# A change to a kernel

A Trainium2 kernel in Tile for eight cores. Each change is traced through the code before it is run; then its result is given, and at the end why.

## The inputs

From the reference program:

~~~python
kernel_name = 'mk_vit_tower_d1_tok_img1024_r4_5c4c7e'
~~~

The reference program's inputs, by name, type and shape, before any split over the cores:

~~~text
x: bfloat16 [64, 3, 224, 224]
L0_tok_W: bfloat16 [768, 256]
L0_attn_Wq_down: bfloat16 [256, 1024]
L0_attn_Wk_down: bfloat16 [256, 1024]
L0_attn_Wv_down: bfloat16 [256, 1024]
L0_attn_Wq_up_c: bfloat16 [64, 8]
L0_attn_Wq_up_e: bfloat16 [64, 8]
L0_attn_Wk_up_c: bfloat16 [64, 8]
L0_attn_Wk_up_e: bfloat16 [64, 8]
L0_attn_Wv_up: bfloat16 [64, 16]
L0_attn_Wc: bfloat16 [256, 256]
L0_ffn_w1: bfloat16 [1024, 256]
L0_ffn_b1: bfloat16 [1024]
L0_ffn_w2: bfloat16 [256, 1024]
L0_ffn_b2: bfloat16 [256]
~~~

## The kernel

This version passes the check below.

~~~python
from contextlib import ExitStack
import numpy as np
import ml_dtypes
import concourse.bass as bass
from concourse import mybir
from concourse.replica_groups import get_cc_xor_peer_info
BF = mybir.dt.bfloat16
FH = mybir.dt.float16
F32 = mybir.dt.float32
ACTF = mybir.ActivationFunctionType
ALU = mybir.AluOpType
AX = mybir.AxisListType
T = 196
NI = 8
PAIR = 2 * T
NG = NI // 2
LAG = 7
NTOK = NI * T
TT = 112
EPS = 1e-5
SHIFT = 24.0
M_MAX = 3.0e4
L_HI = float(np.exp(80.0))
L_LO = float(np.exp(-74.0))
def input_shard_spec():
    return {"x": (("core_a", "core_b", "hbm"), None, None, None)}
def _constants():
    bf = ml_dtypes.bfloat16
    ident = np.eye(128, dtype=np.float32)
    q = np.arange(128)[:, None]
    k = np.arange(128)[None, :]
    mask = np.where(k > q, -1e30, 0.0).astype(np.float32)
    mask4 = np.tile(mask, (1, 4))
    sel = np.zeros((128, 4, 128), np.float32)
    for g in range(4):
        for t in range(4):
            sel[32 * g + t, t, :] = -1.0
    gm = np.zeros((128, 128), np.float32)
    for g in range(4):
        b = 32 * g
        for d in range(8):
            gm[b + d, b + d] = 1.0
            for src in (8, 16):
                for dst in (8, 16):
                    gm[b + src + d, b + dst + d] = 1.0
    ones = np.full((128, 128), 1.0 / 256, np.float32)
    cen = np.zeros((128, 2, 256), np.float32)
    for c in range(2):
        for p in range(128):
            cen[p, c, :] = -1.0 / 256
            cen[p, c, c * 128 + p] += 1.0
    gneg = np.zeros((128, 128), np.float32)
    for g in range(4):
        gneg[32 * g : 32 * g + 32, 32 * g + 24] = -0.5
    bfc = np.concatenate([ident, mask4, ones, cen.reshape(128, -1), gneg], axis=1).astype(bf)
    fhc = np.concatenate([sel.reshape(128, -1), gm, ident], axis=1).astype(np.float16)
    inv = 1.0 / 10000.0 ** (np.arange(0, 8, 2, dtype=np.float32) / 8)
    fr = np.arange(T, dtype=np.float32)[:, None] * inv[None, :]
    emb = np.concatenate([fr, fr], axis=-1).T
    slot = np.concatenate([np.ones((8, T)), np.cos(emb), np.sin(emb), np.zeros((8, T))], axis=0)
    row24 = (np.arange(128) % 32 == 24).astype(np.float32)[:, None]
    tab = np.concatenate([np.tile(np.tile(slot, (4, 1)), (1, 2)), row24], axis=1).astype(np.float32)
    return bfc, fhc, tab
def kernel(tc, ins, outs):
    nc = tc.nc
    out = outs[0]
    x = ins["x"]
    bfc_np, fhc_np, tab_np = _constants()
    fhc_d = nc.inline_tensor(fhc_np, name="fhc")
    bfc_d = nc.inline_tensor(bfc_np, name="bfc")
    tab_d = nc.inline_tensor(tab_np, name="ropetab")
    with (
        tc.tile_pool(name="const", bufs=1) as cp,
        tc.tile_pool(name="wk", bufs=2) as wk,
        tc.tile_pool(name="dram", bufs=1, space=bass.MemoryType.DRAM) as dp,
        tc.tile_pool(name="mm", bufs=4, space=bass.MemoryType.PSUM) as mm,
        tc.tile_pool(name="sps", bufs=2, space=bass.MemoryType.PSUM) as sps,
    ):
        su_cm = tc.tile_pool(name="setup", bufs=1)
        su = su_cm.__enter__()
        nc.scalar.preload_act_table_set("natural_log_exp_and_others")
        xs = []
        def load_x(g, engs):
            t = su.tile([96, 14, 224], BF, name="xs", bufs=2)
            for k in range(6):
                engs[k % len(engs)].dma_start(
                    out=t[16 * k : 16 * k + 16],
                    in_=x[2 * g + k // 3, k % 3].rearrange("(py i) w -> i py w", i=16),
                )
            xs.append(t)
        hsc = [dp.tile([96, 3136], BF, name=f"scr{g}") for g in range(NG)]
        xtok = []
        wd = {}
        def permute_x(g):
            xp = su.tile([96, 3136], BF, name="xp", bufs=2)
            xpv = xp[:].rearrange("p (j py px) -> p j py px", j=16, py=14)
            xsv = xs[g][:].rearrange("p py (px j) -> p j py px", j=16)
            if g == 0:
                nc.vector.tensor_copy(xpv[:, :, 0:9], xsv[:, :, 0:9])
                nc.scalar.copy(xpv[:, :, 9:14], xsv[:, :, 9:14])
            else:
                for j in range(0, 16, 8):
                    nc.vector.tensor_copy(xpv[:, j : j + 8], xsv[:, j : j + 8])
            nc.sync.dma_start(out=hsc[g][:], in_=xp[:])
            if g == 0:
                load_wd("v", nc.sync)
            t = su.tile([98, 4, 768], BF, name="xtok", bufs=2)
            nc.sync.dma_start(
                out=t[:], in_=hsc[g][:].rearrange("p f -> (p f)").rearrange("(a p f) -> p a f", a=4, f=768)
            )
            xtok.append(t)
        ET = mybir.EngineType
        order = ExitStack()
        order.enter_context(tc.manual_schedule(engines={ET.PE, ET.Activation, ET.DVE, ET.Pool, ET.SP}))
        load_x(0, (nc.sync, nc.scalar))
        bfc = cp.tile([128, bfc_np.shape[1]], BF, name="bfc")
        nc.scalar.dma_start(out=bfc[:], in_=bfc_d[:])
        ident = bfc[:, 0:128]
        mask4 = bfc[:, 128:640]
        ones = bfc[:, 640:768]
        cen = bfc[:, 768:1280].rearrange("p (c f) -> p c f", c=2)
        gneg = bfc[:, 1280:1408]
        us = su.tile([128, 48], BF, name="us")
        uo = 0
        uoff = {}
        for n in ("q_up_c", "q_up_e", "k_up_c", "k_up_e", "v_up"):
            w = ins[f"L0_attn_W{n}"]
            d = w.shape[1]
            uoff[n] = uo
            nc.gpsimd.dma_start(out=us[:, uo : uo + d], in_=w[:, :].unsqueeze(0).to_broadcast([2, 64, d]))
            uo += d
        def load_wd(n, eng):
            wd[n] = su.tile([128, 2, 1024], BF, name=f"wd{n}")
            eng.dma_start(out=wd[n][:], in_=ins[f"L0_attn_W{n}_down"].rearrange("(k p) h -> p k h", p=128))
        load_wd("q", nc.scalar)
        permute_x(0)
        load_wd("k", nc.scalar)
        wtok = cp.tile([128, 6, 256], BF, name="wtok")
        nc.scalar.dma_start(out=wtok[:], in_=ins["L0_tok_W"].rearrange("(k p) h -> p k h", p=128))
        fhc = cp.tile([128, fhc_np.shape[1]], FH, name="fhc")
        nc.scalar.dma_start(out=fhc[:], in_=fhc_d[:])
        sel = fhc[:, 0:512].rearrange("p (t k) -> p t k", t=4)
        gmat = fhc[:, 512:640]
        identh = fhc[:, 640:768]
        tabt = cp.tile([128, PAIR + 1], F32, name="tab")
        nc.scalar.dma_start(out=tabt[:], in_=tab_d[:])
        tab = tabt[:, 0:PAIR]
        kone = tabt[:, PAIR : PAIR + 1]
        load_x(1, (nc.sync,))
        wc = cp.tile([128, 2, 256], BF, name="wc")
        w1n = su.tile([128, 8, 256], BF, name="w1n")
        w2n = su.tile([128, 2, 1024], BF, name="w2n")
        b1b = cp.tile([128, 8], BF, name="b1b")
        b1 = cp.tile([128, 8], F32, name="b1")
        b2 = cp.tile([128, 256], BF, name="b2")
        def late_loads():
            load_x(2, (nc.sync,))
            permute_x(1)
            load_x(3, (nc.sync,))
            nc.sync.dma_start(out=wc[:], in_=ins["L0_attn_Wc"].rearrange("(k p) h -> p k h", p=128))
            nc.sync.dma_start(out=w1n[:], in_=ins["L0_ffn_w1"].rearrange("(k p) d -> p k d", p=128))
            nc.sync.dma_start(out=w2n[:], in_=ins["L0_ffn_w2"].rearrange("(k p) h -> p k h", p=128))
            with nc.allow_non_contiguous_dma(reason="small bias"):
                nc.sync.dma_start(out=b1b[:], in_=ins["L0_ffn_b1"].rearrange("(k p) -> p k", p=128))
            nc.sync.dma_start(out=b2[:], in_=ins["L0_ffn_b2"].rearrange("(o d) -> o d", o=1).to_broadcast([128, 256]))
        u = {}
        for n in "qk":
            ut = cp.tile([128, 64], BF, name=f"u{n}")
            nc.gpsimd.memset(ut[:], 0.0)
            c0, e0 = uoff[f"{n}_up_c"], uoff[f"{n}_up_e"]
            for hh in range(2):
                rows = slice(64 * hh, 64 * hh + 64)
                o = 32 * hh
                nc.gpsimd.tensor_copy(ut[rows, o : o + 8], us[rows, c0 : c0 + 8])
                nc.gpsimd.tensor_copy(ut[rows, o + 8 : o + 16], us[rows, e0 : e0 + 8])
                e = us[rows, e0 : e0 + 8].rearrange("p (i two) -> p i two", two=2)
                r = ut[rows, o + 16 : o + 24].rearrange("p (i two) -> p i two", two=2)
                nc.gpsimd.tensor_scalar(r[:, :, 0], e[:, :, 1], -1.0, None, ALU.mult)
                nc.gpsimd.tensor_copy(r[:, :, 1], e[:, :, 0])
            u[n] = ut
        ut = cp.tile([128, 32], BF, name="uv")
        nc.gpsimd.memset(ut[:], 0.0)
        for hh in range(2):
            rows = slice(64 * hh, 64 * hh + 64)
            nc.gpsimd.tensor_copy(ut[rows, 16 * hh : 16 * hh + 16], us[rows, uoff["v_up"] : uoff["v_up"] + 16])
        u["v"] = ut
        eps = cp.tile([128, 1], F32, name="eps")
        nc.gpsimd.memset(eps[:], EPS)
        nshift = cp.tile([128, 1], F32, name="nshift")
        nc.gpsimd.memset(nshift[:], -SHIFT)
        onec = cp.tile([128, 1], F32, name="onec")
        nc.gpsimd.memset(onec[:], 1.0)
        vaug = [cp.tile([128, 2, 16, 17], BF, name=f"vaug{i}") for i in range(NI)]
        for i in range(NI):
            nc.gpsimd.memset(vaug[i][:, :, :, 16], 1.0)
        rcall = cp.tile([128, NG, 2, 2, 16], F32, name="rcall")
        nc.gpsimd.memset(rcall[:], 1.0)
        qas = [cp.tile([128, 4, PAIR], FH, name=f"qa{g}") for g in range(NG)]
        kas = [cp.tile([128, 4, PAIR], FH, name=f"ka{g}") for g in range(NG)]
        hts = [cp.tile([128, 2, PAIR], BF, name=f"ht{g}") for g in range(NG)]
        h1t = cp.tile([128, 2, NTOK], BF, name="h1t")
        z2t = cp.tile([128, 2, NTOK], BF, name="z2t")
        wf = {}
        for n, width in (("q", 64), ("k", 64), ("v", 32)):
            wdt = su.tile([128, 8, 256], BF, name="wdt", bufs=2)
            for i in range(2):
                ps = mm.tile([128, 8, 128], BF, name="mmt", tag="mm")
                for j in range(8):
                    nc.tensor.transpose(ps[:, j, :], wd[n][:, i, j * 128 : (j + 1) * 128], ident)
                (nc.scalar.copy if i else nc.vector.tensor_copy)(wdt[:, :, i * 128 : (i + 1) * 128], ps[:])
            wf[n] = cp.tile([128, 2, 8 * width], FH, name=f"wf{n}")
            for i in range(2):
                ps = mm.tile([128, 512], F32, name="mmt", tag="mm")
                for j in range(8):
                    nc.tensor.matmul(
                        ps[:, j * width : (j + 1) * width],
                        wdt[:, j, i * 128 : (i + 1) * 128],
                        u[n][:],
                        start=True,
                        stop=True,
                    )
                nc.scalar.activation(
                    wf[n][:, i, :], ps[:, 0 : 8 * width], ACTF.Copy, scale=0.25 if n == "q" else 1.0
                )
        w1t = cp.tile([128, 2, 1024], BF, name="w1t")
        w2t = cp.tile([128, 8, 256], BF, name="w2t")
        alpha1 = cp.tile([128, 8], F32, name="alpha1")
        alpha2 = cp.tile([128, 2], F32, name="alpha2")
        def binarize():
            nc.gpsimd.tensor_copy(b1[:], b1b[:])
            nc.vector.tensor_reduce(alpha1[:], w1n[:], AX.X, ALU.add, apply_absolute_value=True)
            nc.vector.tensor_scalar(alpha1[:], alpha1[:], 1.0 / 256, None, ALU.mult)
            yield
            nc.vector.tensor_reduce(alpha2[:], w2n[:], AX.X, ALU.add, apply_absolute_value=True)
            nc.vector.tensor_scalar(alpha2[:], alpha2[:], 1.0 / 1024, None, ALU.mult)
            yield
            s1 = su.tile([128, 8, 256], BF, name="s1")
            nc.scalar.activation(s1[:], w1n[:], ACTF.Sign)
            s2 = su.tile([128, 2, 1024], BF, name="s2")
            nc.scalar.activation(s2[:], w2n[:], ACTF.Sign)
            yield
            for i in range(2):
                nc.vector.tensor_scalar(s2[:, i, :], s2[:, i, :], alpha2[:, i : i + 1], None, ALU.mult)
            for i in range(2):
                yield
                ps = mm.tile([128, 8, 128], BF, name="mmt", tag="mm")
                for j in range(8):
                    nc.tensor.transpose(ps[:, j, :], s1[:, j, i * 128 : (i + 1) * 128], ident)
                nc.vector.tensor_copy(w1t[:, i, :], ps[:].rearrange("p j f -> p (j f)"))
                ps = mm.tile([128, 8, 128], BF, name="mmt", tag="mm")
                for j in range(8):
                    nc.tensor.transpose(ps[:, j, :], s2[:, i, j * 128 : (j + 1) * 128], ident)
                nc.vector.tensor_copy(w2t[:, :, i * 128 : (i + 1) * 128], ps[:])
        def layernorm(src, n, zdst):
            hc = []
            sq = wk.tile([128, 2, PAIR], BF, name="sq", bufs=2)
            for m in range(2):
                ps = mm.tile([128, 512], F32, name="mmt", tag="mm")
                for c in range(2):
                    nc.tensor.matmul(
                        ps[:, 0:n], cen[:, c, m * 128 : (m + 1) * 128], src(c), start=(c == 0), stop=(c == 1)
                    )
                nc.scalar.activation(sq[:, m, 0:n], ps[:, 0:n], ACTF.Square)
                hc.append(ps)
            yield
            var = mm.tile([128, 512], F32, name="mmt", tag="mm")
            for m in range(2):
                nc.tensor.matmul(var[:, 0:n], ones, sq[:, m, 0:n], start=(m == 0), stop=(m == 1))
            rstd = wk.tile([128, PAIR], F32, name="rstd", bufs=2)
            nc.scalar.activation(rstd[:, 0:n], var[:, 0:n], ACTF.Ln, bias=eps[:])
            nc.scalar.activation(rstd[:, 0:n], rstd[:, 0:n], ACTF.Exp, scale=-0.5)
            for m in range(2):
                nc.vector.tensor_tensor(zdst[:, m, 0:n], hc[m][:, 0:n], rstd[:, 0:n], op=ALU.mult)
        def front(g):
            qa, ka, ht = qas[g], kas[g], hts[g]
            xt = wk.tile([128, 6, PAIR], BF, name="xt", bufs=1)
            for fp in range(3):
                yield
                ps = mm.tile([128, 2, PAIR], BF, name="mmt", tag="mm")
                for f2 in range(2):
                    f = 2 * fp + f2
                    for a in range(4):
                        nc.tensor.transpose(
                            ps[:, f2, a * 98 : (a + 1) * 98],
                            xtok[g][:, a, f * 128 : (f + 1) * 128],
                            ident[0:98, 0:98],
                        )
                (nc.vector.tensor_copy if fp == 1 else nc.scalar.copy)(xt[:, 2 * fp : 2 * fp + 2, :], ps[:])
            for m in range(2):
                yield
                ps = mm.tile([128, 512], F32, name="mmt", tag="mm")
                for f in range(6):
                    nc.tensor.matmul(
                        ps[:, 0:PAIR], wtok[:, f, m * 128 : (m + 1) * 128], xt[:, f, :], start=(f == 0), stop=(f == 5)
                    )
                nc.scalar.copy(ht[:, m, :], ps[:, 0:PAIR])
            zt = wk.tile([128, 2, PAIR], FH, name="zt", bufs=2)
            yield
            yield from layernorm(lambda c: ht[:, c, :], PAIR, zt)
            kt = wk.tile([128, 4, PAIR], FH, name="kt", bufs=2)
            def kq(t):
                ps = sps.tile([128, 2, 512], F32, name="s", tag="s")
                for i, n in enumerate("kq"):
                    for c in range(2):
                        nc.tensor.matmul(
                            ps[:, i, 0:PAIR], wf[n][:, c, t * 128 : (t + 1) * 128], zt[:, c, :], start=(c == 0), stop=(c == 1)
                        )
                for i, dst in enumerate((kt, qa)):
                    nc.vector.tensor_tensor(dst[:, t, :], ps[:, i, 0:PAIR], tab, op=ALU.mult)
            prs = {}
            def gsum(t):
                ps = mm.tile([128, 512], F32, name="mmt", tag="mm")
                nc.tensor.matmul(ps[:, 0:PAIR], gmat, kt[:, t, :], start=True, stop=True)
                nc.scalar.activation(ka[:, t, :], ps[:, 0:PAIR], ACTF.Identity, bias=kone)
                tmp = wk.tile([128, PAIR], BF, name="tmp", bufs=2)
                prs[t] = wk.tile([128, PAIR], BF, name="pr", bufs=4)
                if t % 2:
                    nc.gpsimd.tensor_tensor(tmp[:], qa[:, t, :], ka[:, t, :], op=ALU.add)
                    nc.gpsimd.tensor_tensor(prs[t][:], tmp[:], qa[:, t, :], op=ALU.mult)
                else:
                    nc.vector.tensor_tensor(tmp[:], qa[:, t, :], ka[:, t, :], op=ALU.add)
                    nc.vector.tensor_tensor(prs[t][:], tmp[:], qa[:, t, :], op=ALU.mult)
            def mrow(t):
                ps = mm.tile([128, 512], F32, name="mmt", tag="mm")
                nc.tensor.matmul(ps[:, 0:PAIR], gneg, prs[t][:], start=True, stop=True)
                nc.vector.scalar_tensor_tensor(
                    qa[:, t, :], ps[:, 0:PAIR], -M_MAX, qa[:, t, :], op0=ALU.max, op1=ALU.add
                )
            def vproj(im):
                va = vaug[2 * g + im]
                o = im * T
                ps = mm.tile([128, 2, 256], F32, name="mmt", tag="mm")
                for kk, (k0, kn) in enumerate(((0, 128), (128, 68))):
                    for c in range(2):
                        nc.tensor.matmul(
                            ps[0:kn, kk, :], zt[:, c, o + k0 : o + k0 + kn], wf["v"][:, c, :], start=(c == 0), stop=(c == 1)
                        )
                    nc.scalar.copy(va[0:kn, kk, :, 0:16], ps[0:kn, kk, :].rearrange("p (h d) -> p h d", h=16))
            yield
            kq(0)
            yield
            kq(1)
            gsum(0)
            yield
            kq(2)
            gsum(1)
            yield
            kq(3)
            mrow(0)
            yield
            gsum(2)
            vproj(0)
            yield
            gsum(3)
            mrow(1)
            yield
            vproj(1)
            mrow(2)
            yield
            mrow(3)
            yield
        def row_max(g, im):
            qa, ka, o = qas[g], kas[g], im * T
            mr = wk.tile([128, 2, 4, 32], FH, name="mr", bufs=1)
            nc.gpsimd.memset(mr[:], 0.0)
            for gp in range(2):
                s = sps.tile([128, 2, 512], F32, name="s", tag="s")
                for a in range(2):
                    nc.tensor.matmul(s[:, a, :], ident, mask4, start=True, stop=False, skip_group_check=True)
                for t in range(4):
                    for a in range(2):
                        r = slice(32 * (2 * gp + a), 32 * (2 * gp + a) + 32)
                        nc.tensor.matmul(
                            s[:, a, t * 128 : (t + 1) * 128], qa[r, t, o : o + 128], ka[r, t, o : o + 128],
                            start=False, stop=True, skip_group_check=True,
                        )
                nc.vector.reduce_max(
                    mr[:, 0, 2 * gp : 2 * gp + 2, 0:4], s[:].rearrange("p a (t k) -> p a t k", t=4), axis=AX.X
                )
                for tp in range(2):
                    s = sps.tile([128, 2, 512], F32, name="s", tag="s")
                    for t2 in range(2):
                        t = 2 * tp + t2
                        for a in range(2):
                            r = slice(32 * (2 * gp + a), 32 * (2 * gp + a) + 32)
                            nc.tensor.matmul(
                                s[0:68, a, t2 * T : (t2 + 1) * T], qa[r, t, o + 128 : o + T], ka[r, t, o : o + T],
                                start=(t2 == 0), stop=False, skip_group_check=True,
                            )
                    for a in range(2):
                        nc.tensor.matmul(
                            s[0:68, a, 0 : 2 * T].rearrange("p (t k) -> p t k", t=2)[:, :, 128:T],
                            ident[0:68, 0:68],
                            mask4[0:68].rearrange("p (t k) -> p t k", t=4)[:, 0:2, 0:68],
                            start=False, stop=True, skip_group_check=True,
                        )
                    nc.vector.reduce_max(
                        mr[0:68, 1, 2 * gp : 2 * gp + 2, 2 * tp : 2 * tp + 2],
                        s[0:68, :, 0 : 2 * T].rearrange("p a (t k) -> p a t k", t=2),
                        axis=AX.X,
                    )
            mt = wk.tile([128, T], FH, name="mt", bufs=1)
            ps = mm.tile([128, 1024], FH, name="mmt", tag="mm")
            nc.tensor.transpose(ps[:, 0:128], mr[:, 0].rearrange("p g t -> p (g t)"), identh)
            nc.tensor.transpose(ps[:, 128:T], mr[0:68, 1].rearrange("p g t -> p (g t)"), identh[0:68, 0:68])
            nc.vector.tensor_copy(mt[:], ps[:, 0:T])
            return mt
        def attend(g, im, yt, exact):
            qa, ka, va, o = qas[g], kas[g], vaug[2 * g + im], im * T
            if exact:
                mt = row_max(g, im)
            bias = {} if exact else {"bias": nshift[:]}
            p0 = wk.tile([128, 2, 2, 2, 2, T], BF, name="p0", bufs=2)
            p1 = wk.tile([128, 2, 2, 4, 68], BF, name="p1", bufs=2)
            def scores(kn, k0, gp, ts, width, pv, n):
                s = sps.tile([128, 2, 512], F32, name="s", tag="s")
                for i, t in enumerate(ts):
                    rs = [slice(32 * (2 * gp + a), 32 * (2 * gp + a) + 32) for a in range(2)]
                    for a in range(2):
                        nc.tensor.matmul(
                            s[0:kn, a, i * width : (i + 1) * width], ka[rs[a], t, o + k0 : o + k0 + kn],
                            qa[rs[a], t, o + k0 : o + T], start=(i == 0), stop=not exact, skip_group_check=True,
                        )
                    for a in range(2 if exact else 0):
                        nc.tensor.matmul(
                            s[0:kn, a, i * width : (i + 1) * width], sel[rs[a], t, 0:kn], mt[rs[a], k0:T],
                            start=False, stop=True, skip_group_check=True,
                        )
                kw = dict(bias)
                if kw:
                    kw["bias"] = nshift[0:kn]
                nc.scalar.activation(
                    pv, s[0:kn, :, 0 : len(ts) * width].rearrange("p a (t k) -> p a t k", t=len(ts)), ACTF.Exp, **kw
                )
                pm = pv.rearrange("p a t k -> p (a t) k")[:, :, 0:kn]
                nc.gpsimd.affine_select(
                    pm, pm, pattern=[[0, 2 * len(ts)], [1, kn]], compare_op=ALU.is_ge, fill=0.0, base=0,
                    channel_multiplier=-1,
                )
            for gp in range(2):
                for tp in range(2):
                    scores(128, 0, gp, (2 * tp, 2 * tp + 1), T, p0[:, gp, tp], 4)
                    yield
                scores(68, 128, gp, (0, 1, 2, 3), 68, p1[0:68, gp], 8)
                yield
            yb = wk.tile([128, 2, 256], BF, name="yb", bufs=2)
            for qt, (q0, qn) in enumerate(((0, 128), (128, 68))):
                if qt:
                    yield
                ps = mm.tile([128, 512], F32, name="mmt", tag="mm")
                yv = ps[:, 0:272].rearrange("p (h d) -> p h d", d=17)
                for h in range(16):
                    if h and h % (8 >> qt) == 0:
                        yield
                    t, gr = h // 4, h % 4
                    pk0 = p0[:, gr // 2, t // 2, gr % 2, t % 2, q0 : q0 + qn]
                    nc.tensor.matmul(yv[0:qn, h, :], pk0, va[:, 0, h, :], start=True, stop=(qt == 0), skip_group_check=True)
                    if qt == 1:
                        nc.tensor.matmul(
                            yv[0:qn, h, :], p1[0:68, gr // 2, gr % 2, t, :], va[0:68, 1, h, :], start=False, stop=True, skip_group_check=True
                        )
                rc = rcall[0:qn, g, im, qt, :]
                nc.vector.reciprocal(rc, yv[0:qn, :, 16])
                nc.vector.tensor_tensor(
                    yb[0:qn, qt, :].rearrange("p (h d) -> p h d", h=16),
                    yv[0:qn, :, 0:16],
                    rc.unsqueeze(2).to_broadcast([qn, 16, 16]),
                    op=ALU.mult,
                )
            yield
            ps = mm.tile([128, 2, 512], BF, name="mmt", tag="mm")
            for c in range(2):
                nc.tensor.transpose(ps[:, c, 0:128], yb[:, 0, c * 128 : (c + 1) * 128], ident)
                nc.tensor.transpose(ps[:, c, 128:T], yb[0:68, 1, c * 128 : (c + 1) * 128], ident[0:68, 0:68])
            nc.scalar.copy(yt[:, :, o : o + T], ps[:, :, 0:T])
        def post(g, yt):
            gs = slice(g * PAIR, (g + 1) * PAIR)
            for m in range(2):
                if m:
                    yield
                ps = mm.tile([128, 512], F32, name="mmt", tag="mm")
                for c in range(2):
                    nc.tensor.matmul(
                        ps[:, 0:PAIR], wc[:, c, m * 128 : (m + 1) * 128], yt[:, c, :], start=(c == 0), stop=(c == 1)
                    )
                nc.vector.tensor_tensor(h1t[:, m, gs], ps[:, 0:PAIR], hts[g][:, m, :], op=ALU.add)
            yield
            yield from layernorm(lambda c: h1t[:, c, gs], PAIR, z2t[:, :, gs])
            yield
        def run(gen, n=None):
            for _ in range(1000 if n is None else n):
                if next(gen, run) is run:
                    return False
            return True
        def chain(*gens):
            for gen in gens:
                yield from gen
        def nothing():
            yield
        def steps(gen, n):
            for _ in range(n):
                run(gen, 1)
                yield
        bz = binarize()
        def xload(g):
            permute_x(g)
            yield
        ps = mm.tile([128, 512], F32, name="mmt", tag="mm")
        for _ in range(14):
            nc.tensor.matmul(ps[:], ident, mask4, start=True, stop=True)
        fronts = [front(g) for g in range(NG)]
        for slot in range(LAG * (NG - 1) + 24):
            if slot == 4:
                late_loads()
            for g in range(2, NG):
                if slot == LAG * (g - 2) + 9:
                    run(xload(g))
            for g in range(NG):
                if slot >= LAG * g:
                    run(fronts[g], 1)
        for g in range(NG):
            run(fronts[g])
        side = nothing()
        tail = None
        yts = [wk.tile([128, 2, PAIR], BF, name="yt", bufs=4) for g in range(NG)]
        for i in range(NI):
            g, im = divmod(i, 2)
            att = attend(g, im, yts[g], False)
            extra = []
            if im == 0 and g > 0:
                extra.append(post(g - 1, yts[g - 1]))
            if g == 0 or im == 1:
                extra.append(steps(bz, 2))
            run(att, 1)
            run(side, 1)
            for k in range(5):
                run(att, 1)
                if tail is not None:
                    run(tail, 1)
                run(side, 1)
            if tail is not None:
                run(tail)
            run(side)
            side = chain(*extra)
            tail = att
        run(side)
        run(bz)
        run(tail)
        run(post(NG - 1, yts[NG - 1]))
        order.close()
        okt = wk.tile([128, NG * 64], F32, name="okt", bufs=1)
        okl = wk.tile([128, NG * 64], F32, name="okl", bufs=1)
        rcf = rcall[:].rearrange("p g i q h -> p (g i q h)")
        nc.vector.tensor_scalar(okt[:], rcf, 1.0 / L_HI, None, ALU.is_ge)
        nc.vector.tensor_scalar(okl[:], rcf, 1.0 / L_LO, None, ALU.is_le)
        nc.vector.tensor_tensor(okt[:], okt[:], okl[:], op=ALU.mult)
        okm = wk.tile([128, 1], F32, name="okm", bufs=1)
        nc.vector.tensor_reduce(okm[:], okt[:], AX.X, ALU.min)
        okp = mm.tile([128, 512], F32, name="mmt", tag="mm")
        nc.tensor.matmul(okp[0:1, 0:1], onec[:], okm[:], start=True, stop=True)
        oki = wk.tile([1, 1], mybir.dt.int32, name="oki", bufs=1)
        nc.vector.tensor_copy(oki[:], okp[0:1, 0:1])
        good = nc.values_load(oki[0:1, 0:1], min_val=0, max_val=128)
        with tc.If(good < 128):
            for g in range(NG):
                yt = wk.tile([128, 2, PAIR], BF, name="yt", bufs=4)
                for im in range(2):
                    run(attend(g, im, yt, True))
                run(post(g, yt))
        su_cm.__exit__(None, None, None)
        fp_cm = tc.tile_pool(name="ffn", bufs=1)
        fp = fp_cm.__enter__()
        NA = NTOK // TT
        pieces = [(0, 4), (4, 8), (8, 12), (12, 14)]
        every = [fp.tile([TT, 8, b - a, 256], BF, name=f"every{i}") for i, (a, b) in enumerate(pieces)]
        mine = [fp.tile([TT, b - a, 256], BF, name=f"mine{i}") for i, (a, b) in enumerate(pieces)]
        for i, e in enumerate(every):
            (nc.gpsimd if i % 2 else nc.vector).memset(e[:], 0.0)
        ov = out.rearrange("b t d -> (b t) d").rearrange("(r s) d -> r s d", r=8)
        with tc.collective(
            replica_groups=[list(range(8))], shared_outs=[e[:] for e in every], sems=len(pieces)
        ) as cc:
            for pi, (a0, a1) in enumerate(pieces):
                f0, n = a0 * TT, (a1 - a0) * TT
                gt = fp.tile([128, 8, 448], BF, name="gt", bufs=1)
                for j in range(8):
                    ps = mm.tile([128, 512], F32, name="mmt", tag="mm")
                    for c in range(2):
                        nc.tensor.matmul(
                            ps[:, 0:n], w1t[:, c, j * 128 : (j + 1) * 128], z2t[:, c, f0 : f0 + n], start=(c == 0), stop=(c == 1)
                        )
                    nc.scalar.activation(
                        gt[:, j, 0:n], ps[:, 0:n], ACTF.Gelu, bias=b1[:, j : j + 1], scale=alpha1[:, j : j + 1]
                    )
                na = a1 - a0
                gv = gt[:, :, 0:n].rearrange("p j (s a) -> p j s a", a=na)
                hv = h1t[:, :, f0 : f0 + n].rearrange("p c (s a) -> p c s a", a=na)
                for a in range(na):
                    ps = mm.tile([128, 512], F32, name="mmt", tag="mm")
                    for c in range(2):
                        nc.tensor.matmul(
                            ps[0:TT, c * 128 : (c + 1) * 128],
                            hv[:, c, :, a],
                            ident,
                            start=(c == 0),
                            stop=False,
                            skip_group_check=True,
                        )
                    for j in range(8):
                        nc.tensor.matmul(
                            ps[0:TT, 0:256], gv[:, j, :, a], w2t[:, j, :], start=False, stop=(j == 7), skip_group_check=True
                        )
                    nc.vector.tensor_tensor(mine[pi][:, a, :], ps[0:TT, 0:256], b2[0:TT, :], op=ALU.add)
                for arm in tc.SwitchCoreId([mybir.EngineType.Pool], n=128):
                    r = arm.logical % 8
                    if r:
                        to = get_cc_xor_peer_info(arm.logical, r)
                        cc.remote_dma(
                            every[pi][:, r], mine[pi][:], remote_sem=cc.sems[pi],
                            pid=to.peer_pid, routing_id=to.peer_routing_id, dma_engine_mask=to.peer_dma_mask,
                        )
                    else:
                        if pi == 0:
                            cc.wait_entry_barrier(synchronizes=[e[:] for e in every])
                        total = sum(get_cc_xor_peer_info(arm.logical + k, k).peer_dma_mask.bit_count() for k in range(1, 8))
                        cc.wait_inc(cc.sems[pi], total, acquire=[every[pi][:]])
                nc.sync.dma_start(
                    out=ov[0, f0 : f0 + n].rearrange("(p a) d -> p (a d)", p=TT),
                    in_=mine[pi][:].rearrange("p a d -> p (a d)"),
                )
                for lo, hi in ((1, 4), (4, 8)):
                    nc.sync.dma_start(
                        out=ov[lo:hi, f0 : f0 + n].rearrange("r (p a) d -> p r (a d)", p=TT),
                        in_=every[pi][:, lo:hi].rearrange("p r a d -> p r (a d)"),
                    )
        fp_cm.__exit__(None, None, None)
~~~

## The check

Each version is built for the chip and then run in the instruction-level simulator with its race detector on. The run must end, and the outputs must be finite and agree with the reference within bounds. A version can fail by a data race, a semaphore race, a deadlock, NaN or inf, wrong values, a read of memory that it has not written, or a refusal by the build. The simulator fills memory that was never written with NaN and refuses most reads of bytes that still belong to an earlier tile. Tile gives a tile its slot at its first write; tiles of one tag take their slots in the order in which the code first writes them, while other ready work may be reordered; a deadlock over slots is found when the kernel is built. The race detector takes semaphore waits and drains, with what follows from them, as order. Queue order serves between TensorE's matmuls and transposes, except in the row-tile case below; on another engine it does not order a compute instruction's write after an earlier compute instruction's read, whatever the distance. It also counts as data races, when nothing orders them, two engines on one PSUM bank and 32-partition quadrant, reads included; two matmuls from different row tiles of one tiling mode into one bank and quadrant; and two Pool instructions in which different Q7 cores both read or both write the same 16 partitions, the cores being counted from each operand's start partition. A wait on an engine's compute instruction covers its earlier compute instructions. Most reads of SBUF or PSUM bytes last written under another tensor's name are refused, padding included.

## Change 1, to the kernel above

~~~diff
--- before.py
+++ after.py
@@ -574,8 +574,6 @@
         pieces = [(0, 4), (4, 8), (8, 12), (12, 14)]
         every = [fp.tile([TT, 8, b - a, 256], BF, name=f"every{i}") for i, (a, b) in enumerate(pieces)]
         mine = [fp.tile([TT, b - a, 256], BF, name=f"mine{i}") for i, (a, b) in enumerate(pieces)]
-        for i, e in enumerate(every):
-            (nc.gpsimd if i % 2 else nc.vector).memset(e[:], 0.0)
         ov = out.rearrange("b t d -> (b t) d").rearrange("(r s) d -> r s d", r=8)
         with tc.collective(
             replica_groups=[list(range(8))], shared_outs=[e[:] for e in every], sems=len(pieces)
~~~

### Trace

1. The single hunk deletes the loop `for i, e in enumerate(every)` with its `memset(e[:], 0.0)`, alternating VectorE (i = 0, 2) and GpSimd (i = 1, 3). It touches the four `every` tiles of pool `ffn`, shapes [112, 8, 4, 256] three times and [112, 8, 2, 256] once, BF. No PSUM bank, semaphore, shape or index is altered.

2. Sizes: one 4-wide `every` is 8·4·256·2 = 16384 bytes per partition, and the 2-wide one is 8192. The total is 57344 bytes, the same as before, so space does not grow.

3. Which waits leave with the memsets? They were the first local writes of `every`. They made VectorE and GpSimd wait for whatever earlier tiles held the slots, the pool `setup` having just been closed by `su_cm.__exit__`. They also gave the entry barrier a local write to follow, through `synchronizes=[e[:] for e in every]`. What remains as claims on the tiles is `shared_outs`, the barrier's `synchronizes`, the `remote_dma` destinations and `acquire=[every[pi][:]]`. Whether the collective's own calls give the tiles their slots is in code that is not printed, so no verdict rests on that.

4. Who writes `every` now? Run the switch for pi = 0. In the arm with logical 0, r = 0: no `remote_dma` is issued; the barrier is waited, then `cc.wait_inc(cc.sems[pi], total, acquire=[every[pi][:]])`. In the arm with logical 1, r = 1: the peer is `get_cc_xor_peer_info(1, 1)`, logical 0, and `mine[0]` goes to its `every[0][:, 1]`. Logical 5, r = 5: the peer is 5 xor 5 = 0, slot 5. Logical 7, r = 7: the peer is again 0, slot 7. So within a group of eight all seven senders target the r = 0 core, slots 1 to 7.

5. Does any sender's own `every` receive data? Core 1 executes the arm for r = 1, which only sends. No printed arm has a peer other than the r = 0 core. Thus on cores 1 to 7 no remote write arrives in `every`, for pi = 0, for the middle piece pi = 2, or for the last, pi = 3.

6. Who reads `every`? After the switch, outside any arm, stand `for lo, hi in ((1, 4), (4, 8))` and `in_=every[pi][:, lo:hi].rearrange("p r a d -> p r (a d)")`. These DMAs are issued on every core. On the r = 0 core they read slots 1 to 7, which seven remote writes filled before `wait_inc` was met; slot 0 is never read, so losing its zeros does no harm there.

7. On core 1, for pi = 0, the first such DMA reads slots 1 to 3 of `every[0]`: 112 partitions, 3·4·256·2 = 6144 bytes each. In the passing code these bytes were the zeros from the deleted memset. Could another line write them? The remaining uses of `every` are `shared_outs`, `synchronizes`, `acquire` and the remote destination view; on core 1 none moves data into local bytes, and the `acquire` sits in an arm that core 1 does not take. Nothing closes the question: the read has no writer.

8. What do those bytes hold? `ffn` opens after `setup` closes. Setup held, per partition, xs 2·6272, xp 2·6272, xtok 2·6144, three `wd` of 4096 each, two `wdt` of 4096 each, and w1n, w2n, s1, s2 of 4096 each: about 74 KB. The freed space can therefore lie beneath the `every` tiles. Either the bytes were last written under a setup tile's name, or they were never written. The check refuses a read in the first case, and in the second they are NaN with no writer.

9. Remaining places: `mine[pi]` is written over all of [112, na, 256] by the `tensor_tensor` with `b2`, one `a` per trip, before it is sent or stored, so dropping the memset does not touch it. `gt` has its Gelu writes over columns 0 to n. On the r = 0 core, order between remote writes and earlier users of the bytes rests on the collective's own calls, whose body is unseen; a race there is possible but not shown.

10. Weighing: the read on cores 1 to 7 is certain on every schedule, from the first piece onward, since the stores are unconditional and the zero fill was those cores' sole writer. A build refusal over a tile with no ordinary write is possible, yet no printed line shows it. The forecast is a refused read of unwritten or stale bytes at the output store of `every`.

Verdict before the run: it reads memory that it has not written, or goes out of bounds (chance of passing: 4 in 100).

### Result

The version read memory that it had not written, or went out of bounds.

~~~text
concourse.bass_interp.WorkerFailure: Worker process crashed during simulation: 2 (exit code 1)
Worker 2 raised RuntimeError: Attempt to read data for sbuf tensor every0_3858 (id: 217) accessed memory that's potentially conflicting with
- xs_402 (line 84, id: 64)
- xs_415 (line 84, id: 67)
~~~

## Why change 1 failed

Another version passed the same check. Against the failing version:

~~~diff
--- before.py
+++ after.py
@@ -617,6 +617,7 @@
                             every[pi][:, r], mine[pi][:], remote_sem=cc.sems[pi],
                             pid=to.peer_pid, routing_id=to.peer_routing_id, dma_engine_mask=to.peer_dma_mask,
                         )
+                        nc.gpsimd.memset(every[pi][:, 1:8].rearrange("p r a d -> p (r a d)"), 0.0)
                     else:
                         if pi == 0:
                             cc.wait_entry_barrier(synchronizes=[e[:] for e in every])
~~~

The stores `in_=every[pi][:, lo:hi].rearrange("p r a d -> p r (a d)")` stand outside the switch, so all eight cores run them. Data reaches `every` only through `cc.remote_dma(every[pi][:, r], mine[pi][:], ...)`. Every sender has r = 1 to 7, and its peer, logical xor r, is the r = 0 core. On worker 2 (core 1, r = 1) nothing arrives; the deleted memset was the sole local writer there. `every` was opened after `su_cm.__exit__` freed setup, so its bytes still carried the tiles `xs_402` and `xs_415`. The read of `every0_3858` was refused; the pair is likely the first store, slots 1 to 3 of `every[0]`.

The deciding rule is the checker's: most reads of SBUF or PSUM bytes last written under another tensor's name are refused, this store's DMA read among them.

The added hunk puts `nc.gpsimd.memset(every[pi][:, 1:8]...)` in the sending arms. Cores 1 to 7 thus define exactly the slots they store, while core 0 relies on its seven arrivals. That is a cure, since the bytes become defined zeros, as before.

On a chip (not run), nothing would stop. Cores 1 to 7 would store stale setup bytes where the passing kernel stores zeros. Whether anyone uses those rows is not printed.

The trace in hindsight. Steps 5 and 7 decided it: no remote write lands on cores 1 to 7, yet their unconditional stores read slots 1 to 7. Step 8 named both ways the read could fail; the message shows the first, with `xs` as the earlier owner. Recounted: 16384 and 8192 bytes per tile, 57344 in all, 6144 per first store, about 74 KB of setup. 

Steps 3, 9 and 10 left open points on unseen lines. The result settles that the build accepts `every` without the memset. The possible race on core 0 did not show in the other version, which has no local write on that core either and passed in the simulator; for change 1 itself, whose run stopped at the refused read, and on a chip it stays open.

To carry over. When an initialising fill of a collective's receive buffer is removed, list per core which slots actually receive data and which are read after the switch; a core that only sends may have had the fill as its only writer.
